# A change to a kernel

A Trainium2 kernel in raw Bass. Each change is traced through the code before it is run; then its result is given, and at the end why.

## The inputs

From the reference program:

~~~python
kernel_name = 'mk_seq_preln_d1_jaxref_r8_71c5eb'
~~~

The reference program's inputs, by name, type and shape:

~~~text
L0_attn_hidden_states: float32 [8, 512, 128]
L0_attn_Wq: float32 [128, 768]
L0_attn_Wk: float32 [128, 768]
L0_attn_Wv: float32 [128, 1536]
L0_attn_Wg: float32 [128, 1536]
L0_attn_Wo: float32 [1536, 128]
L0_attn_conv_q: float32 [768, 4]
L0_attn_conv_k: float32 [768, 4]
L0_attn_conv_v: float32 [1536, 4]
L0_attn_Wgk: float32 [128, 12]
L0_attn_Wb: float32 [128, 12]
L0_attn_b_b: float32 [12]
L0_attn_A_log: float32 [12]
L0_attn_dt_bias: float32 [12]
L0_attn_g_norm_weight: float32 [128]
L0_ffn_Wqkv: float32 [6, 128, 3072]
L0_ffn_q_scale: float32 [6, 64]
L0_ffn_k_scale: float32 [6, 64]
L0_ffn_Wo: float32 [6, 1024, 128]
L0_ffn_ln_g: float32 [6, 128]
L0_ffn_ln_b: float32 [6, 128]
L0_ffn_W1: float32 [6, 128, 682]
L0_ffn_b1: float32 [6, 682]
L0_ffn_W2: float32 [6, 341, 128]
L0_ffn_b2: float32 [6, 128]
~~~

## The kernel

This version passes the check below. Parts that the changes do not touch are left out, as marked.

~~~python
from contextlib import ExitStack
import numpy as np
import concourse.bass as bass
from concourse import mybir
F32 = mybir.dt.float32
BF16 = mybir.dt.bfloat16
ALU = mybir.AluOpType
ACT = mybir.ActivationFunctionType
AX = mybir.AxisListType.X
P = 128
DIM = 128
NSEQ, SEQ = 8, 512
GH, GDK, GDV, TAPS = 12, 64, 128, 4
CHUNK = 64
NCHUNK = SEQ // CHUNK
NPAIR = NSEQ // 2
NTILE = NPAIR * NCHUNK
GRP = 4
NGRP = GH // GRP
LEVELS = 6
DEPTH, HEADS, DH, WIN = 6, 16, 64, 32
INNER = HEADS * DH
FF = int(DIM * 4 * 2 / 3)
FF_TILES = [(0, 128), (128, 128), (256, FF - 256)]
BLK = 128
NBLK = SEQ // BLK
HALF = 256
WPB = BLK // WIN
LN_EPS = 1e-5
NORM_FLOOR = 1e-12
LN_SCALE = 2.0 ** 20
MASKED = -1e30
def constants():
    i = np.arange(P)
    seq = i // CHUNK
    same = seq[:, None] == seq[None, :]
# ... lines 37 to 50 left out
    half = np.arange(0, DH, 2, dtype=np.float32)
# ... lines 52 to 54 left out
    base = ((half + np.float32(0.4 * DH)) / np.float32(1.4 * DH)).astype(np.float32)
    power = (t - SEQ // 2) / np.float32(WIN // 2)
    scale = (base[None, :] ** power[:, None]).astype(np.float32)
    inv = np.float32(1.0) / scale
    cos, sin = np.cos(freqs), np.sin(freqs)
    rope = np.stack([np.concatenate([cos * scale, cos * scale], 1) * 8, np.concatenate([-sin * scale, sin * scale], 1) * 8,
                     np.concatenate([cos * inv, cos * inv], 1), np.concatenate([-sin * inv, sin * inv], 1)])
    rope = rope.reshape(4, NBLK, P, DH).transpose(2, 0, 1, 3).astype(np.float32)
    q = i % WIN
    j = np.arange(2 * WIN)
    ok = (j[None, :] >= q[:, None]) & (j[None, :] <= q[:, None] + WIN)
    first = ok & ~((i[:, None] < WIN) & (j[None, :] < WIN))
    mask = np.stack([np.where(first, 0, MASKED), np.where(ok, 0, MASKED)], 1).astype(np.float32)
    return names, mats, rope, mask
class Mark:
    def __init__(self, lane, value, when=0.0):
        self.lane, self.value, self.when = lane, value, when
class Lane:
    HOP = 0.08
    latest = 0.0
    def __init__(self, sem, step=1):
        self.sem, self.step, self.count, self.queue, self.seen, self.clock = sem, step, 0, [], {}, 0.0
    def after(self, *marks):
        for m in marks:
            if m is not None and self.seen.get(id(m.lane), 0) < m.value:
                self.seen[id(m.lane)] = m.value
                self.clock = max(self.clock, m.when + self.HOP)
                self.queue.append(lambda e, m=m: e.wait_ge(m.lane.sem, m.value))
    def do(self, emit, signal=True, cost=0.1):
        self.clock += cost
        Lane.latest = max(Lane.latest, self.clock)
        if not signal:
            self.queue.append(emit)
            return None
        self.count += self.step
        self.queue.append(lambda e: emit(e).then_inc(self.sem, self.step))
        return Mark(self, self.count, self.clock)
    def now(self):
        return Mark(self, self.count, self.clock)
    def play(self, engine):
        for emit in self.queue:
            emit(engine)
def weave(*streams):
    live, parked = [[0.0, i, s] for i, s in enumerate(streams)], []
    while live:
        live.sort(key=lambda x: (x[0], x[1]))
        entry = live.pop(0)
        Lane.latest = -1.0
        ended = False
        try:
            next(entry[2])
        except StopIteration:
            ended = True
        if not ended and Lane.latest < 0:
            parked.append(entry)
            continue
        for p in parked:
            p[0] = max(p[0], entry[0])
        live += parked
        parked = []
        if not ended:
            entry[0] = Lane.latest
            live.append(entry)
    assert not parked, "every stream waits for another"
class Arena:
    def __init__(self, tensor, cols):
        self.t, self.cols, self.at = tensor, cols, 0
    def take(self, *shape):
        n = int(np.prod(shape))
        assert self.at + n <= self.cols, (self.at, n, self.cols)
        v = self.t[:, self.at:self.at + n]
        self.at += n
        if len(shape) == 1:
            return v
        names = "abcd"[:len(shape)]
        return v.rearrange(f"p ({' '.join(names)}) -> p {' '.join(names)}", **dict(zip(names, shape)))
def build(nc, dram, out, names, nseq=NSEQ, depth=DEPTH):
    ctx = ExitStack()
    with ctx:
        def sem(name):
            return ctx.enter_context(nc.semaphore(name))
        pe, act, dve, pool = Lane(sem("s_pe")), Lane(sem("s_act")), Lane(sem("s_dve")), Lane(sem("s_pool"))
        sp = Lane(sem("s_sp"), 16)
        loads = {}
        def load(name, dst, src, key):
            if key not in loads:
                loads[key] = Lane(sem("s_load_" + key), 16)
            lane = loads[key]
            lane.count += 16
            sp.queue.append(lambda e: e.dma_start(dst, src).then_inc(lane.sem, 16))
            Lane.latest = max(Lane.latest, sp.clock)
            return Mark(lane, lane.count)
        cols = 52900
        arena = Arena(ctx.enter_context(nc.sbuf_tensor("arena", [P, cols], F32)), cols)
        bf = ctx.enter_context(nc.sbuf_tensor("bf", [P, 2 * 64 + P], BF16))
        psum = ctx.enter_context(nc.psum_tensor("banks", [P, 8, 512], F32))
        def free_len(ap):
            return int(np.prod(ap.shape[1:]))
        def cost(lane, ap):
            n = free_len(ap)
            return {id(act): 0.06 + n / 1200, id(dve): 0.07 + n / 960, id(pool): 0.1 + n / 500}[id(lane)]
        def mm(o, lhsT, rhs, start=True, stop=True, signal=False):
            small = lhsT.shape[0] <= 64 or free_len(lhsT) <= 64
            us = max(64, free_len(rhs)) / 2400 * (1 if rhs.dtype == BF16 else 4) * (0.4 if small else 1.0)
            return pe.do(lambda e: e.matmul(o, lhsT, rhs, start=start, stop=stop, skip_group_check=True), signal, us)
        def turn(o, i, signal=False):
            n = i.shape[0]
            return pe.do(lambda e: e.transpose(o, i, mat["ident"][0:n, 0:n]), signal, 0.15)
        def tt(lane, o, a, b, op):
            return lane.do(lambda e: e.tensor_tensor(o, a, b, op), True, cost(lane, o))
        def ts(lane, o, a, s1, op0, s2=None, op1=ALU.bypass):
            return lane.do(lambda e: e.tensor_scalar(o, a, s1, s2, op0, op1), True, cost(lane, o))
        def stt(o, a, s, b, op0, op1):
            return dve.do(lambda e: e.scalar_tensor_tensor(out=o, in0=a, scalar=s, in1=b, op0=op0, op1=op1), True, cost(dve, o))
        def fn(o, a, f, **kw):
            return act.do(lambda e: e.activation(o, a, f, **kw), True, cost(act, o))
        table_set = [None]
        def tables(name):
            if table_set[0] != name:
                table_set[0] = name
                act.do(lambda e: e.preload_act_table_set(name), False, 1.3)
        def total(lane, o, a, op=ALU.add, axis=AX):
            return lane.do(lambda e: e.tensor_reduce(o, a, axis, op), True, cost(lane, a))
        def memset(lane, o, value):
            return lane.do(lambda e: e.memset(o, value), True, cost(lane, o))
        def copy(lane, o, a):
            return lane.do(lambda e: e.tensor_copy(o, a), True, cost(lane, o))
        def recip(o, a):
            return dve.do(lambda e: e.reciprocal(o, a), True, 0.06 + free_len(o) / 150)
        def store(o, a):
            return sp.do(lambda e: e.dma_start(o, a))
        def bc(ap, n):
            return ap.unsqueeze(len(ap.shape)).broadcast_to(list(ap.shape) + [n])
        def bc_at(ap, axis, n):
            v = ap.unsqueeze(axis)
            s = list(v.shape)
            s[axis] = n
            return v.broadcast_to(s)
        resid = arena.take(NSEQ, SEQ + 1)[:, 0:nseq]
# ... lines 194 to 225 left out
        taps.at = arena.at
# ... lines 227 to 244 left out
        m_wo = ts(pool, w_o, w_o, g_norm[:, 0:1], ALU.mult)
# ... lines 246 to 248 left out
        bank_free = [None] * 8
        def layernorm(src, dst, n, banks, tmp, tmp_free, more=()):
            bc_, bv = banks
            pe.after(bank_free[bc_], l_mats, *more)
            m_c = mm(psum[:, bc_, 0:n], mat["centre"], src, signal=True)
            act.after(m_c, tmp_free)
            m_sq = fn(tmp[:, 0, 0:n], psum[:, bc_, 0:n], ACT.Square)
            pe.after(m_sq, bank_free[bv])
            m_v = mm(psum[:, bv, 0:n], mat["mean"], tmp[:, 0, 0:n], signal=True)
            dve.after(m_v, tmp_free)
            m_e = ts(dve, tmp[:, 1, 0:n], psum[:, bv, 0:n], LN_EPS, ALU.add)
            bank_free[bv] = m_e
            return m_c, m_e
        def rsqrt_small(o, a, after, scale=None, eps_=None, floor=None):
            pool.after(m_mh, *after)
            if floor is not None:
                m = ts(pool, o, a, floor, ALU.max)
            elif scale is not None:
                m = ts(pool, o, a, scale, ALU.mult, eps_, ALU.add)
            else:
                m = ts(pool, o, a, eps_, ALU.add)
            pool.after(m)
            return tt(pool, o, o, minus_half[:, 0:1].broadcast_to(list(o.shape)) if len(o.shape) == 2 else
                      minus_half[:, 0:1].unsqueeze(2).broadcast_to(list(o.shape)), ALU.pow)
        def rstd(tmp, m_e, n):
            act.after(m_e)
            m_r = fn(tmp[:, 1, 0:n], tmp[:, 1, 0:n], ACT.Sqrt)
            dve.after(m_r)
            return recip(tmp[:, 1, 0:n], tmp[:, 1, 0:n])
# ... lines 278 to 334 left out
        bank = lambda b: psum[:, b, 0:ng].rearrange("p (t h) -> p t h", h=GH)
# ... lines 336 to 358 left out
        def shifted(pr, c):
            v = xn[:, 2 * pr, c * CHUNK:c * CHUNK + 1]
            return bass.AP(tensor=v.tensor, offset=v.offset, ap=[list(v.ap[0]), [1, TAPS], [SEQ + TAPS - 1, 2], [1, CHUNK]])
        def delta_stream(grp):
            a = Arena(arena.t, resid_cols if grp == NGRP - 1 else arena.cols)
            a.at = 0 if grp == NGRP - 1 else arena.at + grp * stream_cols
            QK = a.take(2, GRP, GDK)
            V = a.take(GRP, GDV)
            SG = a.take(GRP, GDV)
            KV4 = a.take(4, GRP, GDK)
            QV2 = a.take(2, GRP, GDK)
            DT = a.take(GRP, P)
            PT = a.take(GRP, P)
# ... lines 372 to 374 left out
            M = a.take(GRP, P)
            Y = a.take(GRP, P)
            RHS = a.take(GRP, GDV)
            CT = a.take(5, 2, P)
            S = a.take(2, 2, GDV)
# ... lines 380 to 384 left out
            XT = PT
            NT = matrix(QK)
            T = matrix(KV4[:, 0:2])
            R = matrix(QV2)
            U = DT
            A, B = 2 * grp, 2 * grp + 1
            AB = psum[:, A:A + 2, :]
# ... lines 392 to 396 left out
            for t in range(ntile):
# ... lines 398 to 543 left out
                O = AB[:, :, 0:2 * GDV].rearrange("p u (h n) -> p u h n", h=2)
# ... lines 545 to 593 left out
        def reset_bank_free():
            for b in range(8):
                bank_free[b] = None
        reset_bank_free()
        lt = Arena(arena.t, arena.cols)
        lt.at = xn_at = base_mark + nseq * SEQ
        ln_tmp = lt.take(2, 2, SEQ)
        m_z = memset(pool, resid[64:P, :, 0:1], 0.0)
        tmp_free = [None, None]
        for s in range(nseq):
# ... lines 604 to 606 left out
            dve.after(m_r)
            tt(dve, resid[0:64, s, 0:SEQ], psum[0:64, 2 * i, :], ln_tmp[0:64, i, 1, :], ALU.mult)
            m = tt(dve, resid[64:P, s, 1:SEQ + 1], psum[64:P, 2 * i, :], ln_tmp[64:P, i, 1, :], ALU.mult)
            bank_free[2 * i] = m
            tmp_free[i] = m
# ... lines 612 to 619 left out
        arena.at = base_mark
        LAYER_BUFS = 2
        rope0 = arena.take(4, NBLK, DH)
        qk_scale = arena.take(2, DH)
        w1_raw = arena.take(2 * FF)
        weights = [{
            "rope": arena.take(4, NBLK, DH),
            "qkv": arena.take(3 * INNER),
            "out": arena.take(8, DIM),
            "w1": arena.take(2 * FF),
            "w2": arena.take(3, DIM),
            "ln": arena.take(2),
            "b1": arena.take(6),
            "b2": arena.take(1),
        } for _ in range(LAYER_BUFS)]
        SLOTS = 3
        QT = arena.take(SLOTS, 8 * BLK)
        KT = arena.take(SLOTS, 8 * (WIN + BLK))
        V4 = arena.take(SLOTS, (1 + WPB) * 4 * DH)
        ATT = arena.take(2, SEQ)
        qk_tmp = [[arena.take(HEADS, DH) for _ in range(3)] for _ in range(3)]
        back_tmp = [{"PR": arena.take(2, HEADS, WIN), "PT": arena.take(4, 2 * BLK), "OT": arena.take(8, BLK),
                     "mx": arena.take(HEADS), "sm": arena.take(HEADS)} for _ in range(2)]
        stats = arena.take(6, HEADS)
        half_log = arena.take(1)
        ffn_at = arena.at
        LT = arena.take(2, SEQ)
        XN = arena.take(SEQ)
        G = arena.take(3, SEQ)
        qt = lambda n: QT[:, n % SLOTS].rearrange("p (h q) -> p h q", h=8)
        kt = lambda n: KT[:, n % SLOTS].rearrange("p (h q) -> p h q", h=8)
        v4 = lambda n: V4[:, n % SLOTS].rearrange("p (w g d) -> p w g d", g=4, d=DH)
        mask_bf = bf[:, 0:128].rearrange("p (k n) -> p k n", k=2)
        ident_bf = bf[:, 128:256]
        mask_f = LT[:, 0, 0:128].rearrange("p (k n) -> p k n", k=2)
        load("rope", rope0, dram["c_rope"], "rope")
        l_rope = load("mask", mask_f, dram["c_mask"], "rope")
        pool.after(l_rope)
        m_maskbf = copy(pool, mask_bf, mask_f)
        memset(pool, half_log, 0.5 * float(np.log(LN_SCALE)))
        m_idbf = copy(pool, ident_bf, mat["ident"])
        for lane in (pe, act, dve, sp):
            lane.after(m_idbf)
        pairs = [[k, ()] for k in range(4)]
        def take_pair():
            k, marks = pairs.pop(0)
            pe.after(*marks)
            return k
        def give_pair(k, *marks):
            pairs.append([k, marks])
        def bank(k, i):
            return psum[:, 2 * k + i, :]
        def both(k):
            return psum[:, 2 * k:2 * k + 2, :]
        nblocks = depth * nseq * NBLK
        where = lambda n: (n // (nseq * NBLK), n // NBLK % nseq, n % NBLK)
        done_q, done_k, done_v, done_scores, done_av = {}, {}, {}, {}, {}
        copied_k, copied_v = {}, {}
        att_part, done_att_read, done_ffn, ready = {}, {}, {}, {}
        unfinished = {ly: 2 * nseq * NBLK + nseq * NBLK * 2 + nseq for ly in range(depth)}
        used = {}
        def finish(ly):
            unfinished[ly] -= 1
            if unfinished[ly] == 0:
                used[ly] = [pe.now(), act.now(), dve.now(), pool.now()]
        def prepare(ly):
            while ly >= LAYER_BUFS and ly - LAYER_BUFS not in used:
                yield
            before = used.get(ly - LAYER_BUFS, [])
            W = weights[ly % LAYER_BUFS]
            raw_free = ready.get(ly - 1, [])
            sp.after(*before, *raw_free)
            k = f"lw{ly % 2}"
            load("w", qk_scale[:, 0, :], dram["q_scale"][ly].partition_broadcast(P), k)
            load("w", qk_scale[:, 1, :], dram["k_scale"][ly].partition_broadcast(P), k)
            load("w", W["qkv"], dram["Wqkv"][ly], k)
            for e_ in range(2):
                for u in range(2):
                    load("w", W["out"][64 * u:64 * u + 64, :, :].rearrange("p (e j) n -> p e j n", e=2)[:, e_],
                         dram["Wo2"][ly, (8 * e_ + 4 * u) * DH:(8 * e_ + 4 * u + 4) * DH, :].rearrange("(j d) n -> d j n", d=DH), k)
            load("w", w1_raw, dram["W1"][ly], k)
            for i, (r0, nr) in enumerate(FF_TILES):
                load("w", W["w2"][0:nr, i, :], dram["W2"][ly, r0:r0 + nr, :], k)
                load("w", W["b1"][0:nr, i:i + 1], dram["b1"][ly, r0:r0 + nr].unsqueeze(1), k)
                load("w", W["b1"][0:nr, 3 + i:4 + i], dram["b1"][ly, FF + r0:FF + r0 + nr].unsqueeze(1), k)
            load("w", W["b2"], dram["b2"][ly].unsqueeze(1), k)
            load("w", W["ln"][:, 0:1], dram["ln_g"][ly].unsqueeze(1), k)
            l_w = load("w", W["ln"][:, 1:2], dram["ln_b"][ly].unsqueeze(1), k)
            yield
            pool.after(l_w, l_rope, *before)
            for i in range(2):
                tt(pool, W["rope"][:, 2 * i], rope0[:, 2 * i], bc_at(qk_scale[:, i, :], 1, NBLK), ALU.mult)
                for z in range(2):
                    lo, hi = slice(32 * z, 32 * z + 32), slice(32 * (1 - z), 32 * (1 - z) + 32)
                    tt(pool, W["rope"][:, 2 * i + 1, :, lo], rope0[:, 2 * i + 1, :, lo], bc_at(qk_scale[:, i, hi], 1, NBLK), ALU.mult)
            m_w1 = ts(pool, W["w1"], w1_raw, W["ln"][:, 0:1], ALU.mult)
            while not pairs:
                yield
            k = take_pair()
            pe.after(l_w)
            for i in range(6):
                r0, nr = FF_TILES[i % 3]
                off = (i // 3) * FF + r0
                m_b = mm(bank(k, 0)[0:nr, i:i + 1], w1_raw[:, off:off + nr], W["ln"][:, 1:2], signal=(i == 5))
            dve.after(m_b, l_w)
            for i in (0, 1, 2):
                nr = FF_TILES[i][1]
                m = tt(dve, W["b1"][0:nr, i:6:3], W["b1"][0:nr, i:6:3], bank(k, 0)[0:nr, i:6:3], ALU.add)
            give_pair(k, m)
            ready[ly] = [m_w1, m, l_w]
        def queries_or_keys(n, i, tmp):
            ly, s, b = where(n)
            x_mark = done_ffn.get((ly - 1, s))
            while ly not in ready or (ly > 0 and x_mark is None) or not pairs or (n >= SLOTS and n - SLOTS not in done_scores) \
                    or (i == 1 and b > 0 and n - 1 not in done_k):
                yield
                x_mark = done_ffn.get((ly - 1, s))
            W = weights[ly % LAYER_BUFS]
            SQ, QN, T1 = qk_tmp[tmp]
            stat, guess = stats[:, tmp, :], stats[:, 3 + tmp, :]
            k = take_pair()
            pe.after(*ready[ly], x_mark)
            xb = resid[:, s, b * BLK:(b + 1) * BLK]
# ... lines 743 to 763 left out
            dve.after(m_n)
            m_rn = stt(stat, stat, 1.5, guess, ALU.add, ALU.mult)
            dve.after(m_rn, tmp_free[tmp])
            m_qn = tt(dve, QN, flat.rearrange("p (h d) -> p h d", d=DH), bc(stat, DH), ALU.mult)
            give_pair(k, m_qn)
            dve.after(m_qn, *ready[ly])
            for z in range(2):
                lo, hi = slice(32 * z, 32 * z + 32), slice(32 * (1 - z), 32 * (1 - z) + 32)
                m_t2 = tt(dve, SQ[:, :, lo], QN[:, :, hi], bc_at(W["rope"][:, 2 * i + 1, b, lo], 1, HEADS), ALU.mult)
            m_t1 = tt(dve, T1, QN, bc_at(W["rope"][:, 2 * i, b, :], 1, HEADS), ALU.mult)
            dve.after(m_t1, m_t2)
            m_t1 = tt(dve, T1, T1, SQ, ALU.add)
            yield
            while not pairs:
                yield
            k = take_pair()
            pe.after(m_t1)
            for hp in range(8):
                m_tt = turn(bank(k, hp // 4)[:, (hp % 4) * P:(hp % 4 + 1) * P],
                            T1[:, 2 * hp:2 * hp + 2, :].rearrange("p h d -> p (h d)"), hp == 7)
            act.after(m_tt, done_scores.get(n - SLOTS), copied_k.get(n - SLOTS + 1))
            dst = qt(n) if i == 0 else kt(n)[:, :, WIN:]
            m_ev = fn(dst, both(k).rearrange("p a (h n) -> p (a h) n", n=P), ACT.Copy)
            give_pair(k, m_ev)
            tmp_free[tmp] = m_tt
            if i == 0:
                done_q[n] = m_ev
            else:
                pool.after(done_k.get(n - 1) if b else None, done_scores.get(n - SLOTS))
                if b:
                    m = copy(pool, kt(n)[:, :, 0:WIN], kt(n - 1)[:, :, BLK:BLK + WIN])
                else:
                    m = memset(pool, kt(n)[:, :, 0:WIN], 0.0)
                copied_k[n] = m
                done_k[n] = m_ev
            finish(ly)
            yield
        def values(n):
            ly, s, b = where(n)
            while ly not in ready or (ly > 0 and (ly - 1, s) not in done_ffn) or not pairs or (n >= SLOTS and n - SLOTS not in done_av) \
                    or (b > 0 and n - 1 not in done_v):
                yield
            W = weights[ly % LAYER_BUFS]
            k = take_pair()
            pe.after(*ready[ly], done_ffn.get((ly - 1, s)))
            wv = W["qkv"][:, 2 * INNER:].rearrange("p (g j d) -> p j g d", g=4, j=4)
            for w in range(WPB):
                xw = resid[:, s, b * BLK + w * WIN:b * BLK + (w + 1) * WIN]
                for j in range(4):
                    m_v = mm(bank(k, w // 2)[32 * j:32 * j + 32, (w % 2) * 256:(w % 2 + 1) * 256].rearrange("p (g d) -> p g d", g=4),
                             xw, wv[:, j], signal=(w == WPB - 1 and j == 3))
            act.after(m_v, done_av.get(n - SLOTS), copied_v.get(n - SLOTS + 1))
            m_ev = fn(v4(n)[:, 1:].rearrange("p w g d -> p (w g d)"), both(k).rearrange("p a n -> p (a n)"), ACT.Copy)
            give_pair(k, m_ev)
            pool.after(done_v.get(n - 1) if b else None, done_av.get(n - SLOTS))
            if b:
                m = copy(pool, v4(n)[:, 0], v4(n - 1)[:, WPB])
            else:
                m = memset(pool, v4(n)[:, 0], 0.0)
            copied_v[n] = m
            done_v[n] = m_ev
            finish(ly)
            yield
        def attend(n, tmp):
            ly, s, b = where(n)
            while n not in done_q or n not in done_k or n not in done_v or not pairs \
                    or (b == 0 and s * depth + ly >= 0 and att_slot(ly, s) not in att_free):
                yield
            W = weights[ly % LAYER_BUFS]
            B = back_tmp[tmp]
            PR, mx, sm, OT = B["PR"], B["mx"], B["sm"], B["OT"]
            PT = B["PT"].rearrange("p g (k n) -> p g k n", k=2)
            k = take_pair()
            pe.after(done_q[n], done_k[n], copied_k[n], *ready[ly])
            for par in range(2):
                mm(bank(k, par).rearrange("p (h n) -> p h n", h=8), ident_bf,
                   bc_at(mask_bf[:, 0 if b == 0 else 1, :], 1, 8), True, False)
            for hp in range(8):
                for w in range(WPB):
                    for par in range(2):
                        rows = slice(64 * par, 64 * par + 64)
                        m_sc = mm(bank(k, par)[32 * w:32 * w + 32, hp * 64:(hp + 1) * 64], qt(n)[rows, hp, w * WIN:(w + 1) * WIN],
                                  kt(n)[rows, hp, w * WIN:(w + 2) * WIN], False, True, signal=(hp == 7 and w == 3 and par == 1))
            done_scores[n] = m_sc
            dve.after(m_sc, back_free[tmp])
            sc = both(k)
            m_mx = total(dve, mx.rearrange("p (h u) -> p u h", u=2), sc.rearrange("p u (h n) -> p u h n", h=8), ALU.max)
            dve.after(m_mx)
            for par in range(2):
                m_sub = tt(dve, PR.rearrange("p k (h u) n -> p u h k n", u=2)[:, par],
                           sc[:, par, :].rearrange("p (h k n) -> p h k n", h=8, k=2), bc(bc(mx[:, par::2], 2), WIN), ALU.subtract)
            give_pair(k, m_sub)
            yield
            act.after(m_sub)
            tables("natural_log_exp_and_others")
            m_ex = fn(PR, PR, ACT.Exp)
            yield
            dve.after(m_ex)
            m_sm = total(dve, sm, PR.rearrange("p k h n -> p h k n"), ALU.add, mybir.AxisListType.XY)
            dve.after(m_sm)
            m_sm = recip(sm, sm)
            dve.after(m_sm)
            m_pr = tt(dve, PR, PR, bc(bc_at(sm, 1, 2), WIN), ALU.mult)
            yield
            while not pairs:
                yield
            k = take_pair()
            pe.after(m_pr)
            for z in range(2):
                for g in range(4):
                    m_tp = turn(bank(k, z)[:, g * P:(g + 1) * P], PR[:, z, 4 * g:4 * g + 4, :].rearrange("p h n -> p (h n)"),
                                z == 1 and g == 3)
            act.after(m_tp, back_free[tmp])
            for z in range(2):
                m_prt = fn(PT[:, :, 1 - z, :], bank(k, z).rearrange("p (g n) -> p g n", g=4), ACT.Copy)
            give_pair(k, m_prt)
            yield
            while len(pairs) < 2:
                yield
            k0, k1 = take_pair(), take_pair()
            banks = [bank(k0, 0), bank(k0, 1), bank(k1, 0), bank(k1, 1)]
            pe.after(m_prt, done_v[n], copied_v[n])
            started = set()
            for w in range(WPB + 1):
                for g in range(4):
                    for j in range(4):
                        e_, u = divmod(g, 2)
                        rows = slice(32 * j, 32 * j + 32)
                        q0, q1 = max(0, (w - 1) * WIN), min(BLK, (w + 1) * WIN)
                        o = banks[j][64 * u:64 * u + 64, e_ * BLK + q0:e_ * BLK + q1]
                        if w == 0:
                            rhs = PT[rows, g, 1, 0:WIN]
                        elif w == WPB:
                            rhs = PT[rows, g, 0, BLK - WIN:BLK]
                        else:
                            rhs = window_pair(PT, rows, g, w)
                            o = o.rearrange("p (k n) -> p k n", k=2)
                        first = (j, u) not in started
                        started.add((j, u))
                        m_av = mm(o, v4(n)[rows, w, g, :], rhs, first, w == WPB, signal=(w == WPB and g == 3 and j == 3))
            done_av[n] = m_av
            ov = OT.rearrange("p (e j) n -> p j e n", e=2)
            act.after(m_av)
            m_o1 = fn(ov[:, 0:2], both(k0)[:, :, 0:2 * BLK].rearrange("p j (e n) -> p j e n", e=2), ACT.Copy)
            dve.after(m_av)
            m_o2 = copy(dve, ov[:, 2:4], both(k1)[:, :, 0:2 * BLK].rearrange("p j (e n) -> p j e n", e=2))
            give_pair(k0, m_o1)
            give_pair(k1, m_o2)
            yield
            while not pairs:
                yield
            k = take_pair()
            pe.after(m_o1, m_o2)
            for i in range(8):
                m_wo = mm(bank(k, 0)[:, 0:BLK], W["out"][:, i, :], OT[:, i, :], i == 0, i == 7, signal=(i == 7))
            back_free[tmp] = m_wo
            slot = att_slot(ly, s)
            act.after(m_wo, att_free[slot])
            m_y = fn(ATT[:, slot, b * BLK:(b + 1) * BLK], bank(k, 0)[:, 0:BLK], ACT.Copy)
            give_pair(k, m_y)
            att_part.setdefault((ly, s), []).append(m_y)
            if len(att_part[ly, s]) == NBLK:
                del att_free[slot]
            finish(ly)
            yield
        def feed_forward(ly, s):
            while len(att_part.get((ly, s), ())) < NBLK:
                yield
            W = weights[ly % LAYER_BUFS]
            slot = att_slot(ly, s)
            xs = resid[:, s, 0:SEQ]
            lo, hi = resid[0:64, s, 0:SEQ], resid[64:P, s, 1:SEQ + 1]
            dve.after(*att_part[ly, s])
            tt(dve, lo, lo, ATT[0:64, slot, :], ALU.add)
            m_x = tt(dve, hi, hi, ATT[64:P, slot, :], ALU.add)
            att_free[slot] = m_x
            yield
            while not pairs:
                yield
            k = take_pair()
            pe.after(m_x)
            m_c = mm(bank(k, 0), mat["centre"], xs, signal=True)
            act.after(m_c, ffn_free[0])
            m_sq = fn(LT[:, 0, :], bank(k, 0), ACT.Square)
            yield
            pe.after(m_sq)
            m_v = mm(bank(k, 1), mat["mean"], LT[:, 0, :], signal=True)
            dve.after(m_v)
            m_e = ts(dve, LT[:, 1, :], bank(k, 1), LN_EPS, ALU.add)
            yield
            act.after(m_e)
# ... lines 955 to 973 left out
            def first_product(i):
                r0, nr = FF_TILES[i % 3]
                off = (i // 3) * FF + r0
                return mm(place[i][0:nr], W["w1"][:, off:off + nr], XN, signal=True)
            def gated(j, m_a):
                nr = FF_TILES[j][1]
                dve.after(m_a, m_g, *ready[ly])
                return stt(G[0:nr, j, :], place[j][0:nr], W["b1"][0:nr, j:j + 1], G[0:nr, j, :], ALU.add, ALU.mult)
            m_p = [first_product(i) for i in (3, 4, 5, 0)]
            act.after(m_p[2], ffn_free[0], *ready[ly])
            tables("gelu_and_others")
            for j in range(3):
                nr = FF_TILES[j][1]
                m_g = fn(G[0:nr, j, :], place[3 + j][0:nr], ACT.Gelu, bias=W["b1"][0:nr, 3 + j:4 + j])
            m_h = gated(0, m_p[3])
            give_pair(k0, m_g)
            give_pair(k1, m_g, m_h)
            yield
            while not pairs:
                yield
            k = take_pair()
            place[1], place[2] = bank(k, 0), bank(k, 1)
            m_p = [first_product(1), first_product(2)]
            gated(1, m_p[0])
            m_h = gated(2, m_p[1])
            give_pair(k, m_h)
            yield
            while not pairs:
                yield
            k = take_pair()
            pe.after(m_h)
            for j, (r0, nr) in enumerate(FF_TILES):
                m_y = mm(bank(k, 0), W["w2"][0:nr, j, :], G[0:nr, j, :], j == 0, j == 2, signal=(j == 2))
            ffn_free[0] = m_y
            dve.after(m_y)
            stt(lo, bank(k, 0)[0:64], W["b2"][0:64, 0:1], lo, ALU.add, ALU.add)
            m_x = stt(hi, bank(k, 0)[64:P], W["b2"][64:P, 0:1], hi, ALU.add, ALU.add)
            give_pair(k, m_x)
            done_ffn[ly, s] = m_x
            finish(ly)
            yield
        att_slot = lambda ly, s: (ly * nseq + s) % 2
        att_free = {0: None, 1: None}
        tmp_free = {k: None for k in range(3)}
        back_free = [None, None]
        ffn_free = [None]
        def window_pair(PT, rows, g, w):
            v = PT[rows, g, 0, (w - 1) * WIN:(w - 1) * WIN + 1]
            return bass.AP(tensor=v.tensor, offset=v.offset, ap=[list(v.ap[0]), [BLK + WIN, 2], [1, WIN]])
        def worker(tasks, number):
            while tasks:
                make = tasks.pop(0)
                yield from make(number)
        qk_tasks = [lambda tmp, n=n, i=i: queries_or_keys(n, i, tmp) for n in range(nblocks) for i in range(2)]
        value_tasks = [lambda _, n=n: values(n) for n in range(nblocks)]
        attend_tasks = [lambda tmp, n=n: attend(n, tmp) for n in range(nblocks)]
        ffn_tasks = [lambda _, ly=ly, s=s: feed_forward(ly, s) for ly in range(depth) for s in range(nseq)]
        layer_tasks = [lambda _, ly=ly: prepare(ly) for ly in range(depth)]
        weave(worker(layer_tasks, 0), worker(attend_tasks, 0), worker(qk_tasks, 0), worker(attend_tasks, 1), worker(qk_tasks, 1),
              worker(ffn_tasks, 0), worker(qk_tasks, 2), worker(value_tasks, 0))
        layers_done = [pe.now(), act.now(), dve.now(), pool.now()]
        fin = Arena(arena.t, arena.cols)
        fin.at = base_mark
        x1b = fin.take(nseq, SEQ)
        sp.after(*layers_done)
        sp.after(m_park)
        l_x1 = load("x1", x1b, out, "x1")
        dve.after(l_x1, *layers_done)
        tt(dve, x1b[0:64], x1b[0:64], resid[0:64, :, 0:SEQ], ALU.add)
        m = tt(dve, x1b[64:P], x1b[64:P], resid[64:P, :, 1:SEQ + 1], ALU.add)
        sp.after(m)
        m_out = store(out, x1b)
# ... lines 1046 to 1048 left out
        def _(e):
            sp.play(e)
        @block.tensor
        def _(e):
            pe.play(e)
        @block.scalar
        def _(e):
            act.play(e)
        @block.vector
        def _(e):
            dve.play(e)
        @block.gpsimd
        def _(e):
            pool.play(e)
def arrays(inputs):
    names, mats, rope, mask = constants()
    a = {"c_mats": mats, "c_rope": rope, "c_mask": mask}
    a["xT"] = np.ascontiguousarray(np.asarray(inputs["L0_attn_hidden_states"]).transpose(2, 0, 1))
    for n in ("Wq", "Wk", "Wv", "Wg", "Wo", "Wgk", "Wb", "b_b", "A_log", "dt_bias", "g_norm_weight"):
        a[n] = np.asarray(inputs["L0_attn_" + n])
    for n in ("conv_q", "conv_k", "conv_v"):
        a[n + "T"] = np.ascontiguousarray(np.asarray(inputs["L0_attn_" + n]).T)
    for n in ("Wqkv", "q_scale", "k_scale", "ln_g", "ln_b", "W1", "b1", "W2", "b2"):
        a[n] = np.asarray(inputs["L0_ffn_" + n])
    a["Wo2"] = np.asarray(inputs["L0_ffn_Wo"])
    return names, {k: np.ascontiguousarray(v) for k, v in a.items()}
def kernel(**inputs):
    import concourse.bacc as bacc
    from concourse.bass_utils import run_bass_kernel_spmd
    names, given = arrays(inputs)
    nc = bacc.Bacc("TRN2", target_bir_lowering=False, num_devices=1)
    dram = {n: nc.dram_tensor("in_" + n, v.shape, F32, kind="ExternalInput").ap() for n, v in given.items()}
    out = nc.dram_tensor("outT", (DIM, NSEQ, SEQ), F32, kind="ExternalOutput").ap()
    build(nc, dram, out, names)
    r = run_bass_kernel_spmd(nc, [{"in_" + n: v for n, v in given.items()}], core_ids=[0])
    return np.ascontiguousarray(r.results[0]["outT"].transpose(1, 2, 0))
~~~

## The check

Each version is built for the chip and then run in the instruction-level simulator with its race detector on. The run must end, and the outputs must be finite and agree with the reference within bounds. A version can fail by a data race, a semaphore race, a deadlock, NaN or inf, wrong values, a read of memory that it has not written, or a refusal by the build. The simulator fills memory that was never written with NaN and refuses most reads of bytes that still belong to an earlier tile.

## Change 1, to the kernel above

~~~diff
--- before.py
+++ after.py
@@ -95,27 +95,13 @@
         for emit in self.queue:
             emit(engine)
 def weave(*streams):
-    live, parked = [[0.0, i, s] for i, s in enumerate(streams)], []
+    live = list(streams)
     while live:
-        live.sort(key=lambda x: (x[0], x[1]))
-        entry = live.pop(0)
-        Lane.latest = -1.0
-        ended = False
-        try:
-            next(entry[2])
-        except StopIteration:
-            ended = True
-        if not ended and Lane.latest < 0:
-            parked.append(entry)
-            continue
-        for p in parked:
-            p[0] = max(p[0], entry[0])
-        live += parked
-        parked = []
-        if not ended:
-            entry[0] = Lane.latest
-            live.append(entry)
-    assert not parked, "every stream waits for another"
+        for s in list(live):
+            try:
+                next(s)
+            except StopIteration:
+                live.remove(s)
 class Arena:
     def __init__(self, tensor, cols):
         self.t, self.cols, self.at = tensor, cols, 0
@@ -635,10 +621,10 @@
         SLOTS = 3
         QT = arena.take(SLOTS, 8 * BLK)
         KT = arena.take(SLOTS, 8 * (WIN + BLK))
-        V4 = arena.take(SLOTS, (1 + WPB) * 4 * DH)
+        V2 = arena.take(SLOTS, WPB * 8 * DH)
         ATT = arena.take(2, SEQ)
         qk_tmp = [[arena.take(HEADS, DH) for _ in range(3)] for _ in range(3)]
-        back_tmp = [{"PR": arena.take(2, HEADS, WIN), "PT": arena.take(4, 2 * BLK), "OT": arena.take(8, BLK),
+        back_tmp = [{"PR": arena.take(HEADS, 2 * WIN), "PT": arena.take(8, BLK),
                      "mx": arena.take(HEADS), "sm": arena.take(HEADS)} for _ in range(2)]
         stats = arena.take(6, HEADS)
         half_log = arena.take(1)
@@ -648,7 +634,7 @@
         G = arena.take(3, SEQ)
         qt = lambda n: QT[:, n % SLOTS].rearrange("p (h q) -> p h q", h=8)
         kt = lambda n: KT[:, n % SLOTS].rearrange("p (h q) -> p h q", h=8)
-        v4 = lambda n: V4[:, n % SLOTS].rearrange("p (w g d) -> p w g d", g=4, d=DH)
+        v2 = lambda n: V2[:, n % SLOTS].rearrange("p (w g d) -> p w g d", g=8, d=DH)
         mask_bf = bf[:, 0:128].rearrange("p (k n) -> p k n", k=2)
         ident_bf = bf[:, 128:256]
         mask_f = LT[:, 0, 0:128].rearrange("p (k n) -> p k n", k=2)
@@ -674,7 +660,7 @@
         nblocks = depth * nseq * NBLK
         where = lambda n: (n // (nseq * NBLK), n // NBLK % nseq, n % NBLK)
         done_q, done_k, done_v, done_scores, done_av = {}, {}, {}, {}, {}
-        copied_k, copied_v = {}, {}
+        copied_k = {}
         att_part, done_att_read, done_ffn, ready = {}, {}, {}, {}
         unfinished = {ly: 2 * nseq * NBLK + nseq * NBLK * 2 + nseq for ly in range(depth)}
         used = {}
@@ -693,10 +679,7 @@
             load("w", qk_scale[:, 0, :], dram["q_scale"][ly].partition_broadcast(P), k)
             load("w", qk_scale[:, 1, :], dram["k_scale"][ly].partition_broadcast(P), k)
             load("w", W["qkv"], dram["Wqkv"][ly], k)
-            for e_ in range(2):
-                for u in range(2):
-                    load("w", W["out"][64 * u:64 * u + 64, :, :].rearrange("p (e j) n -> p e j n", e=2)[:, e_],
-                         dram["Wo2"][ly, (8 * e_ + 4 * u) * DH:(8 * e_ + 4 * u + 4) * DH, :].rearrange("(j d) n -> d j n", d=DH), k)
+            load("w", W["out"], dram["Wo2"][ly].rearrange("(g p) n -> p g n", p=P), k)
             load("w", w1_raw, dram["W1"][ly], k)
             for i, (r0, nr) in enumerate(FF_TILES):
                 load("w", W["w2"][0:nr, i, :], dram["W2"][ly, r0:r0 + nr, :], k)
@@ -800,28 +783,34 @@
             yield
         def values(n):
             ly, s, b = where(n)
-            while ly not in ready or (ly > 0 and (ly - 1, s) not in done_ffn) or not pairs or (n >= SLOTS and n - SLOTS not in done_av) \
-                    or (b > 0 and n - 1 not in done_v):
+            while ly not in ready or (ly > 0 and (ly - 1, s) not in done_ffn) or len(pairs) < 2 or (n >= SLOTS and n - SLOTS not in done_av):
                 yield
             W = weights[ly % LAYER_BUFS]
-            k = take_pair()
-            pe.after(*ready[ly], done_ffn.get((ly - 1, s)))
-            wv = W["qkv"][:, 2 * INNER:].rearrange("p (g j d) -> p j g d", g=4, j=4)
-            for w in range(WPB):
-                xw = resid[:, s, b * BLK + w * WIN:b * BLK + (w + 1) * WIN]
-                for j in range(4):
-                    m_v = mm(bank(k, w // 2)[32 * j:32 * j + 32, (w % 2) * 256:(w % 2 + 1) * 256].rearrange("p (g d) -> p g d", g=4),
-                             xw, wv[:, j], signal=(w == WPB - 1 and j == 3))
-            act.after(m_v, done_av.get(n - SLOTS), copied_v.get(n - SLOTS + 1))
-            m_ev = fn(v4(n)[:, 1:].rearrange("p w g d -> p (w g d)"), both(k).rearrange("p a n -> p (a n)"), ACT.Copy)
-            give_pair(k, m_ev)
-            pool.after(done_v.get(n - 1) if b else None, done_av.get(n - SLOTS))
-            if b:
-                m = copy(pool, v4(n)[:, 0], v4(n - 1)[:, WPB])
-            else:
-                m = memset(pool, v4(n)[:, 0], 0.0)
-            copied_v[n] = m
-            done_v[n] = m_ev
+            wv = W["qkv"][:, 2 * INNER:].rearrange("p (g u d) -> p u g d", u=2, d=DH)
+            if b == 0:
+                dve.after(done_av.get(n - SLOTS))
+                for par in range(2):
+                    m_zero = memset(dve, v2(n)[64 * par:64 * par + WIN, 0], 0.0)
+            for half in range(2):
+                k = take_pair()
+                pe.after(*ready[ly], done_ffn.get((ly - 1, s)))
+                for w in (2 * half, 2 * half + 1):
+                    first = WIN if b == 0 and w == 0 else 0
+                    t0 = b * BLK + (w - 1) * WIN
+                    for par in range(2):
+                        m_v = mm(bank(k, w % 2)[64 * par + first:64 * par + 64].rearrange("p (g d) -> p g d", d=DH),
+                                 resid[:, s, t0 + first:t0 + 2 * WIN], wv[:, par], signal=(w % 2 == 1 and par == 1))
+                act.after(m_v, done_av.get(n - SLOTS))
+                if b == 0 and half == 0:
+                    for par in range(2):
+                        rows = slice(64 * par + WIN, 64 * par + 64)
+                        m_ev = fn(v2(n)[rows, 0].rearrange("p g d -> p (g d)"), bank(k, 0)[rows], ACT.Copy)
+                    m_ev = fn(v2(n)[:, 1].rearrange("p g d -> p (g d)"), bank(k, 1), ACT.Copy)
+                    act.after(m_zero)
+                else:
+                    m_ev = fn(v2(n)[:, 2 * half:2 * half + 2].rearrange("p w g d -> p (w g d)"), both(k).rearrange("p a n -> p (a n)"), ACT.Copy)
+                give_pair(k, m_ev)
+            done_v[n] = [m_ev] + ([m_zero] if b == 0 else [])
             finish(ly)
             yield
         def attend(n, tmp):
@@ -831,8 +820,7 @@
                 yield
             W = weights[ly % LAYER_BUFS]
             B = back_tmp[tmp]
-            PR, mx, sm, OT = B["PR"], B["mx"], B["sm"], B["OT"]
-            PT = B["PT"].rearrange("p g (k n) -> p g k n", k=2)
+            PR, PT, mx, sm = B["PR"], B["PT"], B["mx"], B["sm"]
             k = take_pair()
             pe.after(done_q[n], done_k[n], copied_k[n], *ready[ly])
             for par in range(2):
@@ -850,72 +838,62 @@
             m_mx = total(dve, mx.rearrange("p (h u) -> p u h", u=2), sc.rearrange("p u (h n) -> p u h n", h=8), ALU.max)
             dve.after(m_mx)
             for par in range(2):
-                m_sub = tt(dve, PR.rearrange("p k (h u) n -> p u h k n", u=2)[:, par],
-                           sc[:, par, :].rearrange("p (h k n) -> p h k n", h=8, k=2), bc(bc(mx[:, par::2], 2), WIN), ALU.subtract)
+                m_sub = tt(dve, PR.rearrange("p (h u) n -> p u h n", u=2)[:, par],
+                           sc[:, par, :].rearrange("p (h n) -> p h n", h=8), bc(mx[:, par::2], 2 * WIN), ALU.subtract)
             give_pair(k, m_sub)
             yield
             act.after(m_sub)
             tables("natural_log_exp_and_others")
             m_ex = fn(PR, PR, ACT.Exp)
             yield
+            while not pairs:
+                yield
+            k = take_pair()
+            pe.after(m_ex)
+            for g in range(8):
+                m_tp = turn(bank(k, g // 4)[:, (g % 4) * BLK:(g % 4 + 1) * BLK], PR[:, 2 * g:2 * g + 2, :].rearrange("p h n -> p (h n)"), g == 7)
+            act.after(m_tp, back_free[tmp])
+            m_prt = fn(PT, both(k).rearrange("p a (g n) -> p (a g) n", g=4), ACT.Copy)
+            give_pair(k, m_prt)
             dve.after(m_ex)
-            m_sm = total(dve, sm, PR.rearrange("p k h n -> p h k n"), ALU.add, mybir.AxisListType.XY)
+            m_sm = total(dve, sm, PR)
             dve.after(m_sm)
             m_sm = recip(sm, sm)
-            dve.after(m_sm)
-            m_pr = tt(dve, PR, PR, bc(bc_at(sm, 1, 2), WIN), ALU.mult)
             yield
             while not pairs:
                 yield
             k = take_pair()
-            pe.after(m_pr)
-            for z in range(2):
-                for g in range(4):
-                    m_tp = turn(bank(k, z)[:, g * P:(g + 1) * P], PR[:, z, 4 * g:4 * g + 4, :].rearrange("p h n -> p (h n)"),
-                                z == 1 and g == 3)
-            act.after(m_tp, back_free[tmp])
-            for z in range(2):
-                m_prt = fn(PT[:, :, 1 - z, :], bank(k, z).rearrange("p (g n) -> p g n", g=4), ACT.Copy)
-            give_pair(k, m_prt)
-            yield
-            while len(pairs) < 2:
-                yield
-            k0, k1 = take_pair(), take_pair()
-            banks = [bank(k0, 0), bank(k0, 1), bank(k1, 0), bank(k1, 1)]
-            pe.after(m_prt, done_v[n], copied_v[n])
-            started = set()
-            for w in range(WPB + 1):
-                for g in range(4):
-                    for j in range(4):
-                        e_, u = divmod(g, 2)
-                        rows = slice(32 * j, 32 * j + 32)
-                        q0, q1 = max(0, (w - 1) * WIN), min(BLK, (w + 1) * WIN)
-                        o = banks[j][64 * u:64 * u + 64, e_ * BLK + q0:e_ * BLK + q1]
-                        if w == 0:
-                            rhs = PT[rows, g, 1, 0:WIN]
-                        elif w == WPB:
-                            rhs = PT[rows, g, 0, BLK - WIN:BLK]
-                        else:
-                            rhs = window_pair(PT, rows, g, w)
-                            o = o.rearrange("p (k n) -> p k n", k=2)
-                        first = (j, u) not in started
-                        started.add((j, u))
-                        m_av = mm(o, v4(n)[rows, w, g, :], rhs, first, w == WPB, signal=(w == WPB and g == 3 and j == 3))
+            pe.after(m_prt, *done_v[n])
+            for g in range(8):
+                for w in range(WPB):
+                    for par in range(2):
+                        rows = slice(64 * par, 64 * par + 64)
+                        m_av = mm(bank(k, par)[32 * w:32 * w + 32, g * DH:(g + 1) * DH], PT[rows, g, w * WIN:(w + 1) * WIN],
+                                  v2(n)[rows, w, g, :], signal=(g == 7 and w == WPB - 1 and par == 1))
             done_av[n] = m_av
-            ov = OT.rearrange("p (e j) n -> p j e n", e=2)
-            act.after(m_av)
-            m_o1 = fn(ov[:, 0:2], both(k0)[:, :, 0:2 * BLK].rearrange("p j (e n) -> p j e n", e=2), ACT.Copy)
-            dve.after(m_av)
-            m_o2 = copy(dve, ov[:, 2:4], both(k1)[:, :, 0:2 * BLK].rearrange("p j (e n) -> p j e n", e=2))
-            give_pair(k0, m_o1)
-            give_pair(k1, m_o2)
+            dve.after(m_av, m_sm)
+            O = PR
+            for par in range(2):
+                m_o = tt(dve, O.rearrange("p (h u) d -> p u h d", u=2)[:, par], bank(k, par).rearrange("p (h d) -> p h d", h=8),
+                         bc(sm[:, par::2], DH), ALU.mult)
+            give_pair(k, m_o)
             yield
             while not pairs:
                 yield
             k = take_pair()
-            pe.after(m_o1, m_o2)
+            pe.after(m_o)
+            for g in range(8):
+                m_to = turn(bank(k, g // 4)[:, (g % 4) * BLK:(g % 4 + 1) * BLK], O[:, 2 * g:2 * g + 2, :].rearrange("p h n -> p (h n)"), g == 7)
+            act.after(m_to)
+            m_ot = fn(PT, both(k).rearrange("p a (g n) -> p (a g) n", g=4), ACT.Copy)
+            give_pair(k, m_ot)
+            yield
+            while not pairs:
+                yield
+            k = take_pair()
+            pe.after(m_ot)
             for i in range(8):
-                m_wo = mm(bank(k, 0)[:, 0:BLK], W["out"][:, i, :], OT[:, i, :], i == 0, i == 7, signal=(i == 7))
+                m_wo = mm(bank(k, 0)[:, 0:BLK], W["out"][:, i, :], PT[:, i, :], i == 0, i == 7, signal=(i == 7))
             back_free[tmp] = m_wo
             slot = att_slot(ly, s)
             act.after(m_wo, att_free[slot])
@@ -1017,9 +995,6 @@
         tmp_free = {k: None for k in range(3)}
         back_free = [None, None]
         ffn_free = [None]
-        def window_pair(PT, rows, g, w):
-            v = PT[rows, g, 0, (w - 1) * WIN:(w - 1) * WIN + 1]
-            return bass.AP(tensor=v.tensor, offset=v.offset, ap=[list(v.ap[0]), [BLK + WIN, 2], [1, WIN]])
         def worker(tasks, number):
             while tasks:
                 make = tasks.pop(0)
@@ -1029,7 +1004,7 @@
         attend_tasks = [lambda tmp, n=n: attend(n, tmp) for n in range(nblocks)]
         ffn_tasks = [lambda _, ly=ly, s=s: feed_forward(ly, s) for ly in range(depth) for s in range(nseq)]
         layer_tasks = [lambda _, ly=ly: prepare(ly) for ly in range(depth)]
-        weave(worker(layer_tasks, 0), worker(attend_tasks, 0), worker(qk_tasks, 0), worker(attend_tasks, 1), worker(qk_tasks, 1),
+        weave(worker(layer_tasks, 0), worker(attend_tasks, 0), worker(attend_tasks, 1), worker(qk_tasks, 0), worker(qk_tasks, 1),
               worker(ffn_tasks, 0), worker(qk_tasks, 2), worker(value_tasks, 0))
         layers_done = [pe.now(), act.now(), dve.now(), pool.now()]
         fin = Arena(arena.t, arena.cols)
~~~

### Trace

1. Hunks in order.
- `weave`: plain round robin; changes emission order only, and a stream that is never released would spin at build.
- `V4` becomes `V2` (3 × 2048 columns, was 3 × 1280); `PR` is [16, 64]; `PT` is [8, 128]; `OT` goes.
- `v2` view: w=4, g=8, d=64. `copied_v` goes.
- `W["out"]`: one load, row g·128+p.
- `values`: two pairs, 64-token windows, DVE memsets, ACT copies.
- `attend`: new `PR` layout, transposes straight after Exp, sums on DVE, new AV, scaling into `PR`, a second transpose into `PT`.
- `window_pair` goes; worker order changes.

2. Space. `V2` adds 3 × 768 = 2304 columns. `back_tmp` loses 2 × 1024 = 2048. Net growth is 256 columns, and `base_mark` is left out, so no total can be formed.

3. Shapes in `values`. `wv` splits column g·128+u·64+d, so head = 2g+u. For n=0, w=0: `first` = 32, t0 = −32, lhsT is `resid[:, s, 0:32]`, output partitions 32:64 and 96:128. For b=0, w=1: t0 = 0, tokens 0:64, partitions 0:64 and 64:128. For b=3, w=3: t0 = 448, tokens 448:512, in range. Outputs start at 0, 32, 64 or 96 and have 512 columns, one bank each. Every `mm` has `start=True` on its own quadrants, so nothing accumulates. The b=0 copies read only rows 32:64 and 96:128 of bank 0, which are the rows written. The memsets fill rows 0:32 and 64:96 of window 0, so all of `v2(n)` is written.

4. Value waits. Is slot n%3 overwritten while AV of n−3 reads it? `dve.after(done_av.get(n - SLOTS))` and `act.after(m_v, done_av.get(n - SLOTS))` close it. The removed Pool copy read `v4(n-1)`; no cross-slot read remains, so `copied_v` guards nothing now. AV waits on `*done_v[n]`, the last copy and the last memset; the Trainium skill (PSUM — Partial Sum Buffer) gives the ScalarE and VectorE queues as strict FIFO. `resid` is next written by `feed_forward` after all `att_part`, which follow AV and hence the value matmuls.

5. Layout of attention. Scores: bank par, column block hp, head 2·hp+par. `PR` as "(h u)" puts head 2h+u at `[:, par]`, matching `mx[:, par::2]`. Transpose g takes heads 2g and 2g+1 (128 columns), so `PT[64*par + key, g, query]`. For window w the keys are `kt[w*WIN:(w+2)*WIN]`, tokens b·128+(w−1)·32 onward, equal to t0. AV gives [32 queries, 64] at partitions 32w, bank par, columns g·64. Each write is a single group with `start=True`. The two row tiles (rows 0:64, 64:128) go to different banks, which meets the skill's rule on row tiles. Scaling by `sm[:, par::2]` has one PSUM input. The second transpose puts inner index g·128+par·64+d on `PT[:, g]`, matching "(g p) n". The values agree.

6. `PR` in one task. `m_sub` → `act.after(m_sub)` → Exp → `pe.after(m_ex)` transposes and `dve.after(m_ex)` sums. Both only read SBUF. `m_o` overwrites `PR` after `dve.after(m_av, m_sm)`: `m_av` follows `m_prt`, which follows `m_tp`; `m_sm` covers the sum and the reciprocal. Closed by that wait.

7. `PR`, `mx`, `sm` across tasks of one worker. `dve.after(m_sc, back_free[tmp])` holds `m_wo` of the previous task, which follows `m_ot`, `m_to` and `m_o`. The write of `sm` comes later on DVE. The generator finishes a task before the next starts, so `back_free` is current.

8. `PT`. First write: `act.after(m_tp, back_free[tmp])`. Second write `m_ot` after `act.after(m_to)`; is the AV read of `PT` over? `m_to` follows `pe.after(m_o)`, and `m_o` follows `m_av`. The chain holds by explicit waits.

9. PSUM pairs. Each new pair has one reader engine: ACT for the value copies, `m_prt` and `m_ot`, DVE for `m_o`. Each is returned with the last reader's mark, and `take_pair` makes PE wait for it. In `values` the guard `len(pairs) < 2` covers two takes with no yield between. In half 0 of b=0 the mark is the last of three ACT copies. No bank of these new pairs is read by two engines.

10. Semaphore deadlock. Every `after` names a mark already emitted, so queue order follows emission order and no cycle forms under any interleave. Semaphore counts on compute lanes rise by one in order. The load lane `lw0`/`lw1` is waited at its full count `l_w`, and three fewer loads lower both count and mark alike.

11. Does the new order expose a guard that relied on timing? Three places.
- `copied_k.get(n - SLOTS + 1)`: K(n) needs K(n−2) finished. For b≥1, K(n) starts after K(n−1) is done; for b≥2 this chains to n−2; for b=0, scores of n−3 need K(n−3) only. Three qk workers pop tasks in order Q(n−2), K(n−2), Q(n−1), K(n−1), Q(n), K(n). For b=0, n−2 has b=2 and K(n−2) is gated by `done_k[n-3]` and scores n−5. K(n) is gated by scores n−3, emitted after K(n−3) ended. K(n−2) is released earlier but must still find a pair. For K(n) to be popped, at least three of the five earlier tasks have ended. K(n−1) waits on K(n−2), so if K(n−2) were live, both hold workers and the third runs Q(n) then K(n). Q(n) needs scores n−3 and two pair stages before K(n) starts its own two; K(n−2) is polled every round meanwhile. An overtaking needs long starvation: unlikely, not excluded by a line.
- `att_free`: the guard is at b == 0 only, and `act.after(m_wo, att_free[slot])` indexes the dict at the end. Block b=1 may start while b=0 waits. It can finish with the slot missing only if `feed_forward` two sequences back has not set it. The slot is deleted when that sequence's fourth part lands, and `feed_forward` sets it in its first step. The single ffn worker must first finish the previous sequence. One sequence of attention costs four tasks of about seven steps on two workers, about 14 rounds; a feed-forward has roughly ten yields. The ffn worker keeps up unless starved of pairs; it is sixth in the order, so a `KeyError` at build is possible.
- Pair spin: tasks hold a pair across yields only in `feed_forward` and qk; attend returns its pair before each yield. `values` needs two free pairs and is last, but when others block on it they hold none. The two-pair stage of `feed_forward` and the middle of `queries_or_keys` are left out.

12. `tables` tracks emission order on ACT, which is the queue order; Exp follows its `tables` call in the same step.

13. Weighing. The layouts agree, and no fault is certain on every schedule. The riskiest new access is `m_ot` overwriting `PT` after AV read it, closed by `dve.after(m_av, m_sm)`, `pe.after(m_o)` and `act.after(m_to)`. The residual risks are, in order: a missing `att_free` entry or arena space at build, then the `copied_k` overtaking as a race. The version is expected to pass.

Verdict before the run: it passes the check (chance of passing: 71 in 100).

### Result

The version passed the check.

## Why change 1 passed

A near version failed with a data race:

~~~text
RaceCondition: Serialization hazard (Pool instruction with Q7 core 4 writing SBUF partitions 64-79 then Pool instruction with Q7 core 0 writing SBUF partitions 64-79): the earlier instruction is Pool instruction #2071 and engine Pool is only synchronized with Pool instructions through #2064 when the current instruction issues; two Q7 cores both reading, or both writing, the same 16 SBUF partitions at the same time can corrupt data and hang the Pool engine (seen on trn2 hardware). Make the Pool engine wait for the earlier instruction's completion before it issues the current one.
Earlier instruction:
[cut]
~~~

From that version to this one:

~~~diff
--- before.py
+++ after.py
@@ -788,8 +788,8 @@
             W = weights[ly % LAYER_BUFS]
             wv = W["qkv"][:, 2 * INNER:].rearrange("p (g u d) -> p u g d", u=2, d=DH)
-            pool.after(done_av.get(n - SLOTS))
             if b == 0:
+                dve.after(done_av.get(n - SLOTS))
                 for par in range(2):
-                    m_zero = memset(pool, v2(n)[64 * par:64 * par + WIN, 0], 0.0)
+                    m_zero = memset(dve, v2(n)[64 * par:64 * par + WIN, 0], 0.0)
             for half in range(2):
                 k = take_pair()
~~~

The most exposed new lines are the two memsets in `values` that zero window 0 when `b == 0`: `v2(n)[64 * par:64 * par + WIN, 0]`, partitions 0-31 and 64-95. In the near version both ran on Pool. By the message, a Q7 core 0 write to partitions 64-79 was issued while Pool instruction #2071, whose core 4 wrote the same 16 partitions, was not yet waited for; Pool was synchronized only through #2064. Cores are counted from the operand's start partition, so core 0 on 64-79 is an operand starting at 64, which fits the `par` = 1 memset. Core 4 fits an operand starting at 0, likely a full-height one; the message text naming it is cut. The rule comes from the message: two cores writing the same 16 partitions at once is a hazard, real on trn2. The Trainium skill (GPSIMD Engine Reference) adds that consecutive Pool instructions do not order the cores.

`memset(dve, ...)` removes this: no Q7 core is involved. `dve.after(done_av.get(n - SLOTS))` orders it after the earlier AV read of the slot, and `m_zero` in `done_v[n]` makes AV wait for it. The original `memset(pool, v4(n)[:, 0], 0.0)` started at partition 0, so each core kept its own partitions. Chip behaviour: not run.

The trace in hindsight. Steps 4 and 6 to 10 carried the verdict: each reuse of `V2`, `PR`, `PT` and the PSUM pairs is closed by an explicit wait. The trace noted the DVE memsets and their waits but never asked why they sit on DVE, so it missed the Pool hazard that the near version hit, and named `m_ot` as the riskiest access. Steps 2 and 11 rested on left-out lines (`base_mark`, parts of `feed_forward` and `queries_or_keys`) and on estimated round counts; the printed `attend` has six fixed yields per task, which gives 12 rounds for a sequence where step 11 estimated about 14. The emission order is fixed at build, so the result settles arena space, the `att_free` lookup and the pair spin; no `copied_k` race was reported in the simulator.

To carry over. When a change adds a Pool instruction whose operand starts at a partition other than 0, count its Q7 cores from that start and check the unwaited Pool instructions before and after it for a different core on the same 16 partitions, both reading or both writing. A wait on another engine's mark orders Pool only after the Pool instructions that this mark itself follows; `pool.after(done_av.get(n - SLOTS))` in the near version did not cover #2071.
